# A change to a kernel

A Trainium2 kernel in raw Bass. Each change is traced through the code before it is run; then its result is given, and at the end why.

## The inputs

The reference program's inputs, by name, type and shape:

~~~text
x: float32 [4, 2048, 512]
ctx_768: float32 [4, 77, 384]
L0_xattn_W_text: float32 [512, 512]
L0_xattn_b_text: float32 [512]
L0_xattn_W_audio: float32 [384, 512]
L0_xattn_b_audio: float32 [512]
L0_xattn_W_out: float32 [512, 512]
L0_xattn_b_out: float32 [512]
L0_xattn_g1: float32 [512]
L0_xattn_beta1: float32 [512]
L0_xattn_g2: float32 [512]
L0_xattn_beta2: float32 [512]
L0_xattn_g_out: float32 [512]
L0_xattn_beta_out: float32 [512]
~~~

## The kernel

This version passes the check below. Parts that the changes do not touch are left out, as marked.

~~~python
from contextlib import ExitStack
import concourse.bass as bass
from concourse import mybir
F32 = mybir.dt.float32
F32R = mybir.dt.float32r
ALU = mybir.AluOpType
ACT = mybir.ActivationFunctionType
AX_X = mybir.AxisListType.X
P = 128
EPS = 1e-5
def cross_attention(nc, x, ctx, w_text, b_text, w_audio, b_audio, w_out, b_out,
                    g1, beta1, g2, beta2, g_out, beta_out, out):
    B, L, D = x.shape
    _, S, DA = ctx.shape
    H = w_text.shape[1]
    KD, KA, KH = D // P, DA // P, H // P
    SCALE = float(H) ** -0.5
    assert D == H == 4 * P and DA % P == 0 and S < P
    T = 2
    ROWS = T * P
    STEPS = B * L // ROWS
    PER_BATCH = L // ROWS
    BS = B * S
    KEYS = [(at, min(P, BS - at)) for at in range(0, BS, P)]
    SW = S + 3
    SC = S + 1
    X_AT, X_ROW = 16, D + 32
    B_AT = 512 - P - SW
    QUAD_AT, QUAD_W = B_AT + SW - 1, D + 2
    LIN_B, SCORE_B, NX_B = SW - 1, 0, S
    LIN_A, SCORE_A, NX_A = 0, 1, S + 1
    WIDTH = [SW + D] + [D - k * P + SW for k in range(1, KD)]
    OFFSET = [sum(WIDTH[:k]) for k in range(KD)]
    Y_AT = [OFFSET[0] + SW] + OFFSET[1:]
    COLS = sum(WIDTH)
    FEAT_AT = [OFFSET[0]] + [OFFSET[k] + D - k * P for k in range(1, KD)]
    SCORE_AT = [FEAT_AT[0] + SCORE_B] + [FEAT_AT[k] + SCORE_A for k in range(1, KD)]
    LIN_AT = [FEAT_AT[0] + LIN_B] + [FEAT_AT[k] + LIN_A for k in range(1, KD)]
    NX_AT = [FEAT_AT[0] + NX_B] + [FEAT_AT[k] + NX_A for k in range(1, KD)]
    with ExitStack() as stack:
        def sb(name, shape, dt=F32):
            return stack.enter_context(nc.sbuf_tensor(name, shape, dt))
        def sem(name):
            return stack.enter_context(nc.semaphore(name))
        psT = stack.enter_context(nc.psum_tensor("psT", [P, 512], F32))
        psY = stack.enter_context(nc.psum_tensor("psY", [P, T, 1024], F32))
        psE = stack.enter_context(nc.psum_tensor("psE", [P, 512], F32))
        psO = stack.enter_context(nc.psum_tensor("psO", [P, 512], F32))
        psD = stack.enter_context(nc.psum_tensor("psD", [P, 512], F32))
        B_BANK = (psY[:, 0, 0:512], psY[:, 1, 0:512])
        A_BANK = (psY[:, 0, 512:1024], psY[:, 1, 512:1024])
        ident = sb("ident", [P, P])
# ... lines 53 to 55 left out
        val_lo = sb("val_lo", [S, B, H], F32R)
        score_c = sb("score_c", [P, B, SC])
        score_d = psD[:, 0:BS].rearrange("p (b s) -> p b s", b=B)
        gain = sb("gain", [P, H])
        shift = sb("shift", [P, H])
        neg_half = sb("neg_half", [P, 4])
        xs_rows = sb("xs", [P, B, T, X_ROW])
# ... lines 63 to 65 left out
        sc = sb("sc", [P, B, T, SC])
        sc_part = sb("sc_part", [P, T, SC])
        stat = sb("stat", [P, B, 2 * T])
        stat_eps = sb("stat_eps", [P, B, 2 * T])
        rstd = sb("rstd", [P, B, 2 * T])
        logits = sb("logits", [P, 2, T, S])
        neg_max = sb("neg_max", [P, B, T])
        prob = sb("prob", [P, 2, T, S])
        prob_sum = sb("prob_sum", [P, B, T])
        inv_sum = sb("inv_sum", [P, B, T])
        prob_hi = sb("prob_hi", [S, 2, T * P], F32R)
        prob_lo = sb("prob_lo", [S, 2, T * P], F32R)
        hid = sb("hid", [P, 2, T, H])
        shift2 = sb("shift2", [P, B, T])
        zs = sb("zs", [P, B, T, H])
        waste_dve = sb("waste_dve", [P, 4, H + 32], mybir.dt.bfloat16)
        waste_act = sb("waste_act", [P, 2, H], mybir.dt.bfloat16)
        VECS = (g1, g2, beta2, b_audio, beta1, b_text)
# ... lines 84 to 107 left out
        def borrow(where, n):
            used[where] += n
            assert used[where] <= room[where].shape[1]
            return room[where][:, used[where] - n:used[where]]
# ... lines 112 to 152 left out
        W_BANK = (psT[:], B_BANK[0], psD[:], psO[:])
        V_BANK = (A_BANK[0], A_BANK[1], B_BANK[1], psE[:])
        VAL_BANK = (psT[:], B_BANK[0], A_BANK[1])
        M_BANK = (psD[:], psO[:], A_BANK[0], A_BANK[1])
        C_BANK, D_BANK = psE[:], psD[:]
        x_loaded = [[sem(f"x_loaded{b}{t}") for t in range(T)] for b in range(B)]
        out_stored = [sem(f"out_stored{b}") for b in range(B)]
        xT_psum, x_hi_ready, x_lo_ready = sem("xT_psum"), sem("x_hi_ready"), sem("x_lo_ready")
        projB_psum, proj_psum = sem("projB_psum"), sem("proj_psum")
        part_ready, sc_ready, quad_ready = sem("part_ready"), sem("sc_ready"), sem("quad_ready")
        stat_ready = sem("stat_ready")
        rstd_ready = sem("rstd_ready")
        logits_ready = sem("logits_ready")
        max_ready = sem("max_ready")
        prob_ready = sem("prob_ready")
        inv_ready, probT_psum = sem("inv_ready"), sem("probT_psum")
        prob_hi_ready, prob_lo_ready = sem("prob_hi_ready"), sem("prob_lo_ready")
        mix_psum, hid_ready, sq_ready = sem("mix_psum"), sem("hid_ready"), sem("sq_ready")
        shift2_ready = sem("shift2_ready")
        z_ready, zg_ready, out_ready = sem("z_ready"), sem("zg_ready"), sem("out_ready")
        SHARED = STEPS - 3
        zg_tail, out_tail = sem("zg_tail"), sem("out_tail")
        SEGMENTS = sum(1 for at, w in KEYS for q in range(B) if max(q * S, at) < min((q + 1) * S, at + w))
        f32 = lambda ap: ap.bitcast(F32)
        def pipeline(eng, body):
            for b in range(1, B):
                body(b, 0, lambda lag, b=b: b - lag >= 0)
            with eng.Fori(1, STEPS // B) as i:
                for b in range(B):
                    body(b, i, lambda lag: True)
            for b in range(B):
                body(b, STEPS // B, lambda lag, b=b: b - lag < 0)
        assert T == 2 and B == 4
        def tail(i, b):
            return isinstance(i, int) and (i, b) in ((STEPS // B, 1), (STEPS // B, 2), (STEPS // B, 3))
        def wait_if_positive(eng, s, per, i, const):
            value = per * B * i + const
            if isinstance(i, int) and value <= 0:
                return
            eng.wait_ge(s, value)
        block = stack.enter_context(nc.Block())
        @block.sync
        def _(sp):
            wt_rows = w_text.rearrange("(k p) h -> p k h", p=P)
            for k in range(KD):
                sp.dma_start(wt[:, k, :], wt_rows[:, k, :]).then_inc(wt_loaded[k], 16)
                if k == 1:
                    sp.dma_start(cx, ctx.rearrange("b s d -> s b d")).then_inc(ctx_loaded, 16)
            sp.dma_start(wa[:], w_audio.rearrange("(k p) h -> p k h", p=P)).then_inc(wa_loaded, 16)
            for n, v in enumerate(VECS):
                sp.dma_start(vec_rows[n * KH:(n + 1) * KH, :], v.rearrange("(k p) -> k p", p=P)).then_inc(vec_loaded, 16)
            sp.dma_start(wo, w_out.rearrange("(k p) h -> p k h", p=P)).then_inc(wo_loaded, 16)
            def body(b, i, live):
                if live(0):
                    if isinstance(i, int) and i == 0:
                        if b == 0:
                            sp.wait_ge(wtT_psum, KH)
                            sp.wait_ge(lin_ready, KD)
                        if b == 2:
                            for k in range(KD):
                                at, n = Y_AT[k], D - k * P
                                for buf, made in ((proj_hi, g_hi), (proj_lo, g_lo)):
                                    sp.wait_ge(made, k + 1)
                                    one = f32(buf[:, 0:1, at:at + n])
                                    sp.dma_start(f32(buf[:, 1:B, at:at + n]), one.to_broadcast([P, B - 1, n])).then_inc(t_copied, 16)
                            sp.wait_ge(wo_ready, KH)
                    for t in range(T):
                        wait_if_positive(sp, hid_ready, T, i, T * (b - B) + t + 1)
                        src = x[b, bass.ds(i * ROWS, ROWS), :].rearrange("(p t) d -> p t d", t=T)[:, t, :]
                        sp.dma_start(xs[:, b, t, :], src).then_inc(x_loaded[b][t], 16)
                if isinstance(i, int) and (i, b) == (0, B - 1):
                    for n, (at, w) in enumerate(KEYS):
                        for made, src, dst in ((val_hi_ready, f32(vb_hi), val_hi), (val_lo_ready, vbuf, val_lo)):
                            sp.wait_ge(made, n + 1)
                            for q in range(B):
                                lo, hi = max(q * S, at), min((q + 1) * S, at + w)
                                if lo < hi:
                                    sp.dma_start(f32(dst[lo - q * S:hi - q * S, q, :]), src[lo - at:hi - at, n, :]).then_inc(val_placed, 16)
                if live(5) and not (isinstance(i, int) and B * i + b - 5 >= SHARED):
                    q, j = (b - 5) % B, i + (b - 5) // B
                    wait_if_positive(sp, out_ready, T, i, T * (b - 5) + T)
                    dst = out[q, bass.ds(j * ROWS, ROWS), :].rearrange("(p t) d -> p t d", t=T)
                    sp.dma_start(dst, zs[:, q, :, :]).then_inc(out_stored[q], 16)
            for b in range(B):
                body(b, 0, lambda lag, b=b: b - lag >= 0)
            for b in range(B):
                body(b, 1, lambda lag, b=b: B + b - lag >= 0)
            with sp.Fori(2, STEPS // B) as i:
                for b in range(B):
                    body(b, i, lambda lag: True)
            for k in range(2):
                for b in range(B):
                    body(b, STEPS // B + k, lambda lag, s=k * B + b: lag > 0 and s - lag < 0)
            for q, t, done, count in ((SHARED, 0, out_ready, T * SHARED + 1), (SHARED, 1, out_tail, 1),
                                      (SHARED + 1, 0, out_ready, T * SHARED + 2), (SHARED + 1, 1, out_tail, 2),
                                      (SHARED + 2, 0, out_tail, 3), (SHARED + 2, 1, out_tail, 4)):
                sp.wait_ge(done, count)
                dst = out[q % B, bass.ds(q // B * ROWS, ROWS), :].rearrange("(p t) d -> p t d", t=T)[:, t, :]
                sp.dma_start(dst, zs[:, q % B, t, :]).then_inc(out_stored[q % B], 16)
            for b in range(B):
                sp.wait_ge(out_stored[b], 16 * (PER_BATCH + (1 if b in (SHARED % B, (SHARED + 1) % B, (SHARED + 2) % B) else 0)))
        @block.gpsimd
        def _(pool):
            nc.gpsimd.memset(ident[:], 1.0).then_inc(pool_own, 1)
            nc.gpsimd.memset(mean_of, 1.0 / H).then_inc(ones_ready, 1)
            nc.gpsimd.memset(ones, 1.0).then_inc(ones_ready, 1)
            nc.gpsimd.memset(neg_half[:], -0.5).then_inc(pool_own, 1)
            pool.wait_ge(pool_own, 1)
            nc.gpsimd.affine_select(out=ident[:], in_=ident[:], compare_op=ALU.is_equal, fill=0.0, base=0,
                                    pattern=[[-1, P]], channel_multiplier=1).then_inc(ident_ready, 1)
# ... lines 263 to 280 left out
            for k in range(KH):
                pool.wait_ge(wo_centred, k + 1)
                pool.wait_ge(wo_hi_ready, k + 1)
                nc.gpsimd.tensor_tensor(wo_lo[:, k, :], wo[:, k, :], f32(wo_hi[:, k, :]), ALU.subtract).then_inc(wo_ready, 1)
            pool.wait_ge(osums_ready, KH + 1)
            nc.gpsimd.tensor_scalar(bo_rows[:], bo_rows[:], 1.0, osums[:, KH:KH + 1], ALU.mult, ALU.add).then_inc(bo_ready, 1)
            pool.wait_ge(kvar_ready, 1)
            nc.gpsimd.tensor_tensor(krstd[:, 0:3], kvar[:, 0:3], neg_half[:, 0:3], ALU.pow).then_inc(krstd_ready, 1)
            pool.wait_ge(gs_loaded, 32)
            nc.gpsimd.tensor_scalar(gain[:], gain[:], float(H) ** 0.5, 0.0, ALU.mult, ALU.add).then_inc(gain_ready, 1)
            pool.wait_ge(gain_ready, 1)
            def gain_of(b, i, t):
                wait_if_positive(pool, z_ready, T, i, T * (b - 4) + t + 1)
                nc.gpsimd.tensor_tensor(zs[:, (b - 4) % B, t, :], zs[:, (b - 4) % B, t, :], gain[:], ALU.mult).then_inc(zg_ready, 1)
            def shift_of(b, i, t):
                done = T * (b - 4) + t + 1 - (1 if tail(i, b) and b == 2 else 0)
                wait_if_positive(pool, zg_ready, T, i, done)
                nc.gpsimd.tensor_tensor(zs[:, (b - 4) % B, t, :], zs[:, (b - 4) % B, t, :], shift[:], ALU.add).then_inc(out_ready, 1)
            def body(b, i, live):
                if live(2) or live(4):
                    wait_if_positive(pool, stat_ready, 1, i, b - 1)
                    nc.gpsimd.tensor_tensor(rstd[:, b, :], stat_eps[:, b, :], neg_half[:], ALU.pow).then_inc(rstd_ready, 1)
                if tail(i, b) and b == 3:
                    gain_of(2, i, 0)
                    shift_of(2, i, 0)
                elif live(4):
                    q = (b - 4) % B
                    wait_if_positive(pool, rstd_ready, 1, i, b - 1)
                    nc.gpsimd.tensor_tensor(shift2[:, q, :], sc[:, q, :, S], rstd[:, b, T:2 * T], ALU.mult).then_inc(shift2_ready, 1)
                    if not (tail(i, b) and b == 2):
                        gain_of(b, i, 0)
                        shift_of(b, i, 0)
                    if not tail(i, b):
                        gain_of(b, i, 1)
                        shift_of(b, i, 1)
            pipeline(pool, body)
        @block.scalar
        def _(act):
            act.wait_ge(ones_ready, 1)
            nc.scalar.activation(waste_act[:, 0, 0:1], mean_of[:, 0:1], ACT.Exp).then_inc(act_own, 1)
            def load_row(row, v, loaded):
                act.dma_start(row[:], v.rearrange("(a h) -> a h", a=1).to_broadcast([P, H])).then_inc(loaded, 16)
            nc.scalar.activation(mean_r, mean_of, ACT.Copy).then_inc(mean_r_ready, 1)
            for n, k in enumerate((1, 3)):
                act.wait_ge(wt_loaded[k], 16)
# ... lines 326 to 364 left out
            def value_hi(n):
                w = KEYS[n][1]
                act.wait_ge(val_ready, n + 1)
                nc.scalar.activation(vb_hi[0:w, n, :], vbuf[0:w, n, :], ACT.Copy).then_inc(val_hi_ready, 1)
# ... lines 369 to 385 left out
            def hi_part(b, i, t):
                wait_if_positive(act, xT_psum, T, i, T * b + t + 1)
                wait_if_positive(act, proj_psum, T, i, T * (b - 2) + t + 1)
                nc.scalar.activation(x_hi[:, b % 2, t, :], psT[:], ACT.Copy).then_inc(x_hi_ready, 1)
            def square(b, i, t):
                q = (b - 3) % B
                wait_if_positive(act, hid_ready, T, i, T * (b - 3) + t + 1)
                wait_if_positive(act, sq_ready, T, i, T * (b - 4) + t + 1)
                nc.scalar.activation(waste_act[:, t, :], hid[:, (b - 3) % 2, t, :], ACT.Square,
                                     bias=sc[:, q, t, S:S + 1],
                                     accum_out=stat[:, (b + 1) % B, T + t:T + t + 1]).then_inc(sq_ready, 1)
            def normalise(b, i, t):
                q = (b - 4) % B
                wait_if_positive(act, shift2_ready, 1, i, b - 3)
                stored = i + (b - 4) // B
                if t == 0 and (not isinstance(stored, int) or stored > 0):
                    act.wait_ge(out_stored[q], 16 * stored)
                nc.scalar.activation(zs[:, q, t, :], hid[:, b % 2, t, :], ACT.Identity,
                                     bias=shift2[:, q, t:t + 1], scale=rstd[:, b, T + t:T + t + 1]).then_inc(z_ready, 1)
            def exponentials(b, i):
                q = (b - 2) % B
                wait_if_positive(act, max_ready, 1, i, b - 1)
                wait_if_positive(act, probT_psum, 1, i, b - 3)
                for t in range(T):
                    nc.scalar.activation(prob[:, b % 2, t, :], logits[:, b % 2, t, :], ACT.Exp,
                                         bias=neg_max[:, q, t:t + 1],
                                         accum_out=prob_sum[:, q, t:t + 1]).then_inc(prob_ready, 1)
            def body(b, i, live):
                if tail(i, b) and b == 3:
                    return
                if tail(i, b) and b == 1:
                    square(b, i, 0)
                if tail(i, b) and b == 2:
                    square(b, i, 0)
                    square(b, i, 1)
                if live(0):
                    hi_part(b, i, 0)
                if live(4) and not (tail(i, b) and b == 1):
                    normalise(b, i, 0)
                if live(2):
                    exponentials(b, i)
                if live(4) and not (tail(i, b) and b == 1):
                    normalise(b, i, 1)
                if live(0):
                    hi_part(b, i, 1)
                if live(2):
                    wait_if_positive(act, probT_psum, 1, i, b - 1)
                    wait_if_positive(act, mix_psum, T, i, T * (b - 4) + T)
                    nc.scalar.activation(prob_hi[:, b % 2, :], psE[0:S, 0:T * P], ACT.Copy).then_inc(prob_hi_ready, 1)
                if tail(i, b) and b == 1:
                    square(b, i, 1)
                    normalise(b, i, 0)
                    normalise(b, i, 1)
                elif live(3) and not tail(i, b):
                    square(b, i, 0)
                    square(b, i, 1)
            for t in range(T):
                hi_part(0, 0, t)
            pipeline(act, body)
        @block.vector
        def _(dve):
            own = [0]
            def link(ins):
                own[0] += 1
                ins.then_inc(dve_own, 1)
                dve.wait_ge(dve_own, own[0])
# ... lines 452 to 551 left out
            def lo_part(b, i, t):
                wait_if_positive(dve, x_hi_ready, T, i, T * b + t + 1)
                nc.vector.tensor_tensor(x_lo[:, b % 2, t, :], psT[:], f32(x_hi[:, b % 2, t, :]),
                                        ALU.subtract).then_inc(x_lo_ready, 1)
            def part_of_scores(b, i, t):
                q = (b - 1) % B
                wait_if_positive(dve, projB_psum, T, i, T * (b - 1) + t + 1)
                nc.vector.tensor_tensor(sc_part[:, t, :], psY[:, t, B_AT:B_AT + SC], score_c[:, q, :], ALU.add).then_inc(part_ready, 1)
            def scores_and_quad(b, i, t):
                q = (b - 1) % B
                wait_if_positive(dve, proj_psum, T, i, T * (b - 1) + t + 1)
                wait_if_positive(dve, part_ready, T, i, T * (b - 1) + t + 1)
                at = 512 + D - P + SCORE_A
                nc.vector.tensor_tensor(sc[:, q, t, :], psY[:, t, at:at + SC], sc_part[:, t, :], ALU.add).then_inc(sc_ready, 1)
                nc.vector.tensor_tensor_reduce(out=waste_dve[:, t, 0:QUAD_W], in0=psY[:, t, QUAD_AT:QUAD_AT + QUAD_W],
                                               in1=xs_rows[:, q, t, X_AT - 1:X_AT + D + 1], scale=1.0, scalar=sums[:, 6:7],
                                               op0=ALU.mult, op1=ALU.add,
                                               accum_out=stat[:, (b + 1) % B, t:t + 1]).then_inc(quad_ready, 1)
            def guard(b, i, live):
                if live(2):
                    wait_if_positive(dve, quad_ready, T, i, T * (b - 2) + T)
                wait_if_positive(dve, sq_ready, T, i, T * (b - 4) + T)
                nc.vector.tensor_scalar(stat_eps[:, b, :], stat[:, b, :], H * EPS, H * EPS, ALU.add, ALU.max).then_inc(stat_ready, 1)
            def residual(b, i, t):
                q = (b - 3) % B
                wait_if_positive(dve, mix_psum, T, i, T * (b - 3) + t + 1)
                wait_if_positive(dve, inv_ready, 1, i, b - 2)
                nc.vector.scalar_tensor_tensor(hid[:, (b - 3) % 2, t, :], psO[:], inv_sum[:, q, t:t + 1],
                                               xs[:, q, t, :], ALU.mult, ALU.add).then_inc(hid_ready, 1)
            def body(b, i, live):
                q = (b - 2) % B
                if live(2) or live(4):
                    guard(b, i, live)
                if live(3):
                    residual(b, i, 0)
                if live(1):
                    part_of_scores(b, i, 0)
                if live(2):
                    wait_if_positive(dve, rstd_ready, 1, i, b - 1)
                    wait_if_positive(dve, sc_ready, T, i, T * (b - 2) + T)
                    wait_if_positive(dve, prob_ready, T, i, T * (b - 4) + T)
                    for t in range(T):
                        nc.vector.scalar_tensor_tensor(logits[:, b % 2, t, :], sc[:, q, t, 0:S], rstd[:, b, t:t + 1],
                                                       score_d[:, q, :], ALU.mult, ALU.add).then_inc(logits_ready, 1)
                    wait_if_positive(dve, logits_ready, T, i, T * (b - 2) + T)
                    nc.vector.reduce_max(neg_max[:, q, :], logits[:, b % 2, :, :], axis=AX_X, negate=True).then_inc(max_ready, 1)
                if live(0):
                    lo_part(b, i, 0)
                if live(1):
                    scores_and_quad(b, i, 0)
                if live(3):
                    residual(b, i, 1)
                if live(0):
                    lo_part(b, i, 1)
                if live(2):
                    wait_if_positive(dve, prob_ready, T, i, T * (b - 2) + T)
                    nc.vector.reciprocal(inv_sum[:, q, :], prob_sum[:, q, :]).then_inc(inv_ready, 1)
                    wait_if_positive(dve, prob_hi_ready, 1, i, b - 1)
                    nc.vector.tensor_tensor(prob_lo[:, b % 2, :], psE[0:S, 0:T * P], f32(prob_hi[:, b % 2, :]),
                                            ALU.subtract).then_inc(prob_lo_ready, 1)
                if live(1):
                    part_of_scores(b, i, 1)
                    scores_and_quad(b, i, 1)
                if tail(i, b) and b == 1:
                    tail_gain(SHARED)
                    tail_shift(SHARED, 1)
                if tail(i, b) and b == 2:
                    last_gain(0)
                    last_gain(1)
                    tail_gain(SHARED + 1)
                if tail(i, b) and b == 3:
                    tail_shift(SHARED + 1, 4)
                    last_scale(0)
                    last_scale(1)
            LAST = STEPS - 1
            def tail_gain(q):
                dve.wait_ge(z_ready, T * q + T)
                nc.vector.tensor_tensor(zs[:, q % B, 1, :], zs[:, q % B, 1, :], gain[:], ALU.mult).then_inc(zg_tail, 1)
            def tail_shift(q, gains):
                dve.wait_ge(zg_tail, gains)
                nc.vector.tensor_tensor(zs[:, q % B, 1, :], zs[:, q % B, 1, :], shift[:], ALU.add).then_inc(out_tail, 1)
            def last_gain(t):
                dve.wait_ge(out_stored[LAST % B], 16 * (PER_BATCH - 1))
                dve.wait_ge(hid_ready, T * LAST + t + 1)
                nc.vector.scalar_tensor_tensor(zs[:, LAST % B, t, :], hid[:, LAST % 2, t, :], sc[:, LAST % B, t, S:S + 1],
                                               gain[:], ALU.add, ALU.mult).then_inc(zg_tail, 1)
            def last_scale(t):
                dve.wait_ge(rstd_ready, STEPS + 2)
                nc.vector.scalar_tensor_tensor(zs[:, LAST % B, t, :], zs[:, LAST % B, t, :], rstd[:, LAST % B, T + t:T + t + 1], shift[:],
                                               ALU.mult, ALU.add).then_inc(out_tail, 1)
            for t in range(T):
                lo_part(0, 0, t)
            dve.wait_ge(cd_psum, 1)
            nc.vector.tensor_copy(score_c[:, :, 0:S], C_BANK[:, 0:BS].rearrange("p (b s) -> p b s", b=B)).then_inc(cd_ready, 1)
            dve.wait_ge(cd_psum, 2)
            dve.wait_ge(cd_ready, 1)
            pipeline(dve, body)
        @block.tensor
        def _(pe):
            def parts3(a_hi, a_lo, b_hi, b_lo):
                return (a_hi, b_hi), (a_hi, b_lo), (a_lo, b_hi)
            def keep_busy(count):
                for n in range(count):
                    nc.tensor.matmul(B_BANK[1][:, 0:P], ident[:], ident[:], start=True, stop=True)
# ... lines 656 to 734 left out
            def transpose_x(b, i, t):
                pe.wait_ge(x_loaded[b][t], 16 * (i + 1))
                wait_if_positive(pe, x_lo_ready, T, i, T * b + t)
                for k in range(KD):
                    last = nc.tensor.transpose(psT[:, k * P:(k + 1) * P], xs[:, b, t, k * P:(k + 1) * P], ident[:])
                last.then_inc(xT_psum, 1)
            transpose_x(0, 0, 0)
            pe.wait_ge(pick_ready, 2)
            pe.wait_ge(cd_rows_ready, 1)
            nc.tensor.matmul(C_BANK[:, 0:BS], pick[:, 0, :], cd_rows[:], start=True, stop=True).then_inc(cd_psum, 1)
            pe.wait_ge(m_lo, 1)
            nc.tensor.matmul(D_BANK[:, 0:BS], pick[:, 1, :], cd_rows[:], start=True, stop=True).then_inc(cd_psum, 1)
            pe.wait_ge(m_lo, KD)
            pe.wait_ge(lin_lo_ready, KD)
            transpose_x(0, 0, 1)
            PASSES = [(a, w, k) for k in (1, 0, 2, 3) for a, w in parts3(x_hi, x_lo, proj_hi, proj_lo)]
            def project(b, i, t):
                q, par = (b - 1) % B, (b - 1) % 2
                if isinstance(i, int) and (i, b, t) == (0, 2, 0):
                    pe.wait_ge(t_copied, 2 * 16 * KD)
                wait_if_positive(pe, x_lo_ready, T, i, T * (b - 1) + t + 1)
                wait_if_positive(pe, quad_ready, T, i, T * (b - 2) + t + 1)
                for n, (part, w) in enumerate(parts3(x_hi, x_lo, proj_hi, proj_lo)):
                    last = nc.tensor.matmul(psY[:, t, B_AT:512], part[:, par, t, 0:P], w[:, q, 0:SW + P],
                                            start=(n == 0), stop=(n == 2))
                last.then_inc(projB_psum, 1)
                for n, (part, w, k) in enumerate(PASSES):
                    at, n0 = (SW + P, D - P) if k == 0 else (OFFSET[k], WIDTH[k])
                    to = 512 + max(k - 1, 0) * P
                    last = nc.tensor.matmul(psY[:, t, to:to + n0], part[:, par, t, k * P:(k + 1) * P],
                                            w[:, q, at:at + n0], start=(n == 0), stop=(n == len(PASSES) - 1))
                last.then_inc(proj_psum, 1)
            def mix(b, i, t, lag):
                q = (b - lag) % B
                wait_if_positive(pe, prob_lo_ready, 1, i, b - lag + 1)
                if isinstance(i, int) and (i, b, t) == (0, 2, 0):
                    pe.wait_ge(val_placed, 2 * 16 * SEGMENTS)
                wait_if_positive(pe, hid_ready, T, i, T * (b - lag) + t)
                for n, (pr, v) in enumerate(((prob_hi, val_hi), (prob_hi, val_lo), (prob_lo, val_hi))):
                    last = nc.tensor.matmul(psO[:], pr[:, (b - lag) % 2, t * P:(t + 1) * P], v[:, q, :],
                                            start=(n == 0), stop=(n == 2))
                last.then_inc(mix_psum, 1)
            def body(b, i, live):
                if live(0):
                    transpose_x(b, i, 0)
                if live(1):
                    project(b, i, 0)
                if live(3):
                    mix(b, i, 1, 3)
                if live(0):
                    transpose_x(b, i, 1)
                if live(2):
                    wait_if_positive(pe, prob_ready, T, i, T * (b - 2) + T)
                    wait_if_positive(pe, prob_lo_ready, 1, i, b - 2)
                    for t in range(T):
                        last = nc.tensor.transpose(psE[0:S, t * P:(t + 1) * P], prob[:, b % 2, t, :], ident[:])
                    last.then_inc(probT_psum, 1)
                if live(1):
                    project(b, i, 1)
                if live(2):
                    mix(b, i, 0, 2)
            pipeline(pe, body)
_PRE = "L0_xattn_"
_INS = ["x", "ctx_768"] + [_PRE + n for n in ("W_text", "b_text", "W_audio", "b_audio", "W_out", "b_out",
                                              "g1", "beta1", "g2", "beta2", "g_out", "beta_out")]
def kernel(**inputs):
# ... lines 801 to 806 left out
    for name in _INS:
        a = _np.ascontiguousarray(inputs[name])
        arrays[f"in_{name}_dram"] = a
        args.append(nc.dram_tensor(f"in_{name}_dram", a.shape, _mybir.dt.from_np(a.dtype), kind="ExternalInput").ap())
    shape = inputs["x"].shape
    args.append(nc.dram_tensor("out_dram", shape, _mybir.dt.float32, kind="ExternalOutput").ap())
# ... lines 813 to 816 left out
~~~

## The check

Each version is built for the chip and then run in the instruction-level simulator with its race detector on. The run must end, and the outputs must be finite and agree with the reference within bounds. A version can fail by a data race, a semaphore race, a deadlock, NaN or inf, wrong values, a read of memory that it has not written, or a refusal by the build. The simulator fills memory that was never written with NaN and refuses most reads of bytes that still belong to an earlier tile.

## Change 1, to the kernel above

~~~diff
--- before.py
+++ after.py
@@ -56,6 +56,7 @@
         val_lo = sb("val_lo", [S, B, H], F32R)
         score_c = sb("score_c", [P, B, SC])
         score_d = psD[:, 0:BS].rearrange("p (b s) -> p b s", b=B)
+        floor = psD[:, BS:BS + 2 * T]
         gain = sb("gain", [P, H])
         shift = sb("shift", [P, H])
         neg_half = sb("neg_half", [P, 4])
@@ -170,21 +171,22 @@
         mix_psum, hid_ready, sq_ready = sem("mix_psum"), sem("hid_ready"), sem("sq_ready")
         shift2_ready = sem("shift2_ready")
         z_ready, zg_ready, out_ready = sem("z_ready"), sem("zg_ready"), sem("out_ready")
-        SHARED = STEPS - 3
-        zg_tail, out_tail = sem("zg_tail"), sem("out_tail")
+        LAST = STEPS - 1
+        GAIN_P, SHIFT_P, MIX_P = A_BANK[0], B_BANK[0], A_BANK[1]
+        params_ready, gained_ready, out_tail = sem("params_ready"), sem("gained_ready"), sem("out_tail")
         SEGMENTS = sum(1 for at, w in KEYS for q in range(B) if max(q * S, at) < min((q + 1) * S, at + w))
         f32 = lambda ap: ap.bitcast(F32)
-        def pipeline(eng, body):
+        def pipeline(eng, body, first):
             for b in range(1, B):
                 body(b, 0, lambda lag, b=b: b - lag >= 0)
-            with eng.Fori(1, STEPS // B) as i:
+            for k in range(1, first):
+                for b in range(B):
+                    body(b, k, lambda lag, s=k * B + b: s - lag >= 0)
+            with eng.Fori(first, STEPS // B) as i:
                 for b in range(B):
                     body(b, i, lambda lag: True)
-            for b in range(B):
-                body(b, STEPS // B, lambda lag, b=b: b - lag < 0)
+            body(0, STEPS // B, lambda lag: lag > 0)
         assert T == 2 and B == 4
-        def tail(i, b):
-            return isinstance(i, int) and (i, b) in ((STEPS // B, 1), (STEPS // B, 2), (STEPS // B, 3))
         def wait_if_positive(eng, s, per, i, const):
             value = per * B * i + const
             if isinstance(i, int) and value <= 0:
@@ -228,9 +230,9 @@
                                 lo, hi = max(q * S, at), min((q + 1) * S, at + w)
                                 if lo < hi:
                                     sp.dma_start(f32(dst[lo - q * S:hi - q * S, q, :]), src[lo - at:hi - at, n, :]).then_inc(val_placed, 16)
-                if live(5) and not (isinstance(i, int) and B * i + b - 5 >= SHARED):
-                    q, j = (b - 5) % B, i + (b - 5) // B
-                    wait_if_positive(sp, out_ready, T, i, T * (b - 5) + T)
+                if live(6):
+                    q, j = (b - 6) % B, i + (b - 6) // B
+                    wait_if_positive(sp, out_ready, T, i, T * (b - 6) + T)
                     dst = out[q, bass.ds(j * ROWS, ROWS), :].rearrange("(p t) d -> p t d", t=T)
                     sp.dma_start(dst, zs[:, q, :, :]).then_inc(out_stored[q], 16)
             for b in range(B):
@@ -240,17 +242,16 @@
             with sp.Fori(2, STEPS // B) as i:
                 for b in range(B):
                     body(b, i, lambda lag: True)
-            for k in range(2):
-                for b in range(B):
-                    body(b, STEPS // B + k, lambda lag, s=k * B + b: lag > 0 and s - lag < 0)
-            for q, t, done, count in ((SHARED, 0, out_ready, T * SHARED + 1), (SHARED, 1, out_tail, 1),
-                                      (SHARED + 1, 0, out_ready, T * SHARED + 2), (SHARED + 1, 1, out_tail, 2),
-                                      (SHARED + 2, 0, out_tail, 3), (SHARED + 2, 1, out_tail, 4)):
+            for b in range(3):
+                body(b, STEPS // B, lambda lag: lag > 3)
+            for q, t, done, count in ((LAST - 2, 0, out_ready, T * (LAST - 2) + 1), (LAST - 2, 1, out_tail, 1),
+                                      (LAST - 1, 0, out_tail, 2), (LAST, 0, out_tail, 3), (LAST, 1, out_tail, 4),
+                                      (LAST - 1, 1, out_ready, T * (LAST - 2) + 2)):
                 sp.wait_ge(done, count)
                 dst = out[q % B, bass.ds(q // B * ROWS, ROWS), :].rearrange("(p t) d -> p t d", t=T)[:, t, :]
                 sp.dma_start(dst, zs[:, q % B, t, :]).then_inc(out_stored[q % B], 16)
             for b in range(B):
-                sp.wait_ge(out_stored[b], 16 * (PER_BATCH + (1 if b in (SHARED % B, (SHARED + 1) % B, (SHARED + 2) % B) else 0)))
+                sp.wait_ge(out_stored[b], 16 * (PER_BATCH + (1 if b >= B - 3 else 0)))
         @block.gpsimd
         def _(pool):
             nc.gpsimd.memset(ident[:], 1.0).then_inc(pool_own, 1)
@@ -289,31 +290,50 @@
             pool.wait_ge(gs_loaded, 32)
             nc.gpsimd.tensor_scalar(gain[:], gain[:], float(H) ** 0.5, 0.0, ALU.mult, ALU.add).then_inc(gain_ready, 1)
             pool.wait_ge(gain_ready, 1)
-            def gain_of(b, i, t):
-                wait_if_positive(pool, z_ready, T, i, T * (b - 4) + t + 1)
-                nc.gpsimd.tensor_tensor(zs[:, (b - 4) % B, t, :], zs[:, (b - 4) % B, t, :], gain[:], ALU.mult).then_inc(zg_ready, 1)
-            def shift_of(b, i, t):
-                done = T * (b - 4) + t + 1 - (1 if tail(i, b) and b == 2 else 0)
-                wait_if_positive(pool, zg_ready, T, i, done)
-                nc.gpsimd.tensor_tensor(zs[:, (b - 4) % B, t, :], zs[:, (b - 4) % B, t, :], shift[:], ALU.add).then_inc(out_ready, 1)
+            def gain_of(b, i, t, lag):
+                q = (b - lag) % B
+                wait_if_positive(pool, z_ready, T, i, T * (b - lag) + t + 1)
+                nc.gpsimd.tensor_tensor(zs[:, q, t, :], zs[:, q, t, :], gain[:], ALU.mult).then_inc(zg_ready, 1)
+            def shift_of(b, i, t, lag):
+                q = (b - lag) % B
+                wait_if_positive(pool, zg_ready, T, i, T * (b - lag) + t + 1)
+                nc.gpsimd.tensor_tensor(zs[:, q, t, :], zs[:, q, t, :], shift[:], ALU.add).then_inc(out_ready, 1)
             def body(b, i, live):
                 if live(2) or live(4):
                     wait_if_positive(pool, stat_ready, 1, i, b - 1)
                     nc.gpsimd.tensor_tensor(rstd[:, b, :], stat_eps[:, b, :], neg_half[:], ALU.pow).then_inc(rstd_ready, 1)
-                if tail(i, b) and b == 3:
-                    gain_of(2, i, 0)
-                    shift_of(2, i, 0)
-                elif live(4):
+                if live(4):
                     q = (b - 4) % B
                     wait_if_positive(pool, rstd_ready, 1, i, b - 1)
                     nc.gpsimd.tensor_tensor(shift2[:, q, :], sc[:, q, :, S], rstd[:, b, T:2 * T], ALU.mult).then_inc(shift2_ready, 1)
-                    if not (tail(i, b) and b == 2):
-                        gain_of(b, i, 0)
-                        shift_of(b, i, 0)
-                    if not tail(i, b):
-                        gain_of(b, i, 1)
-                        shift_of(b, i, 1)
-            pipeline(pool, body)
+                if live(5):
+                    gain_of(b, i, 1, 5)
+                    shift_of(b, i, 1, 5)
+                if live(4):
+                    gain_of(b, i, 0, 4)
+                    shift_of(b, i, 0, 4)
+            pipeline(pool, body, 2)
+            def root(n, q, at, w):
+                pool.wait_ge(stat_ready, n)
+                nc.gpsimd.tensor_tensor(rstd[:, q, at:at + w], stat_eps[:, q, at:at + w], neg_half[:, 0:w], ALU.pow).then_inc(rstd_ready, 1)
+            def mean_shift(n, j):
+                pool.wait_ge(rstd_ready, n)
+                nc.gpsimd.tensor_tensor(shift2[:, j % B, :], sc[:, j % B, :, S], rstd[:, j % B, T:2 * T], ALU.mult).then_inc(shift2_ready, 1)
+            root(STEPS, (LAST + 2) % B, 0, 2 * T)
+            mean_shift(STEPS, LAST - 2)
+            gain_of(1, STEPS // B, 1, 5)
+            shift_of(1, STEPS // B, 1, 5)
+            gain_of(1, STEPS // B, 0, 4)
+            shift_of(1, STEPS // B, 0, 4)
+            root(STEPS + 1, (LAST - 1) % B, T, T)
+            mean_shift(STEPS + 1, LAST - 1)
+            for t in range(T):
+                root(STEPS + 2 + t, LAST % B, T + t, 1)
+            q = (LAST - 1) % B
+            pool.wait_ge(z_ready, T * (LAST - 2) + 2)
+            nc.gpsimd.tensor_tensor(zs[:, q, 1, :], zs[:, q, 1, :], gain[:], ALU.mult).then_inc(zg_ready, 1)
+            pool.wait_ge(zg_ready, T * (LAST - 2) + 2)
+            nc.gpsimd.tensor_tensor(zs[:, q, 1, :], zs[:, q, 1, :], shift[:], ALU.add).then_inc(out_ready, 1)
         @block.scalar
         def _(act):
             act.wait_ge(ones_ready, 1)
@@ -410,38 +430,45 @@
                     nc.scalar.activation(prob[:, b % 2, t, :], logits[:, b % 2, t, :], ACT.Exp,
                                          bias=neg_max[:, q, t:t + 1],
                                          accum_out=prob_sum[:, q, t:t + 1]).then_inc(prob_ready, 1)
+            def prob_round(b, i):
+                wait_if_positive(act, probT_psum, 1, i, b - 1)
+                wait_if_positive(act, mix_psum, T, i, T * (b - 4) + T)
+                nc.scalar.activation(prob_hi[:, b % 2, :], psE[0:S, 0:T * P], ACT.Copy).then_inc(prob_hi_ready, 1)
             def body(b, i, live):
-                if tail(i, b) and b == 3:
-                    return
-                if tail(i, b) and b == 1:
-                    square(b, i, 0)
-                if tail(i, b) and b == 2:
-                    square(b, i, 0)
-                    square(b, i, 1)
                 if live(0):
                     hi_part(b, i, 0)
-                if live(4) and not (tail(i, b) and b == 1):
+                if live(3):
+                    square(b, i, 0)
+                if live(4):
                     normalise(b, i, 0)
                 if live(2):
                     exponentials(b, i)
-                if live(4) and not (tail(i, b) and b == 1):
-                    normalise(b, i, 1)
                 if live(0):
                     hi_part(b, i, 1)
                 if live(2):
-                    wait_if_positive(act, probT_psum, 1, i, b - 1)
-                    wait_if_positive(act, mix_psum, T, i, T * (b - 4) + T)
-                    nc.scalar.activation(prob_hi[:, b % 2, :], psE[0:S, 0:T * P], ACT.Copy).then_inc(prob_hi_ready, 1)
-                if tail(i, b) and b == 1:
+                    prob_round(b, i)
+                if live(3):
                     square(b, i, 1)
-                    normalise(b, i, 0)
+                if live(4):
                     normalise(b, i, 1)
-                elif live(3) and not tail(i, b):
-                    square(b, i, 0)
-                    square(b, i, 1)
             for t in range(T):
                 hi_part(0, 0, t)
-            pipeline(act, body)
+            pipeline(act, body, 1)
+            END = STEPS // B
+            act.wait_ge(quad_ready, T * LAST + 1)
+            nc.scalar.activation(GAIN_P, gain[:], ACT.Copy).then_inc(params_ready, 1)
+            nc.scalar.activation(SHIFT_P, shift[:], ACT.Copy).then_inc(params_ready, 1)
+            normalise(1, END, 0)
+            exponentials(1, END)
+            prob_round(1, END)
+            for b in (1, 2):
+                for t in range(T):
+                    square(b, END, t)
+            q = (LAST - 1) % B
+            act.wait_ge(shift2_ready, STEPS - 1)
+            act.wait_ge(out_stored[q], 16 * (PER_BATCH - 1))
+            nc.scalar.activation(zs[:, q, 1, :], hid[:, (LAST - 1) % 2, 1, :], ACT.Identity, bias=shift2[:, q, 1:2],
+                                 scale=rstd[:, q, T + 1:T + 2]).then_inc(z_ready, 1)
         @block.vector
         def _(dve):
             own = [0]
@@ -571,81 +598,100 @@
                 if live(2):
                     wait_if_positive(dve, quad_ready, T, i, T * (b - 2) + T)
                 wait_if_positive(dve, sq_ready, T, i, T * (b - 4) + T)
-                nc.vector.tensor_scalar(stat_eps[:, b, :], stat[:, b, :], H * EPS, H * EPS, ALU.add, ALU.max).then_inc(stat_ready, 1)
-            def residual(b, i, t):
+                nc.vector.scalar_tensor_tensor(stat_eps[:, b, :], stat[:, b, :], H * EPS, floor, ALU.add, ALU.max).then_inc(stat_ready, 1)
+            psO_all = psO[:]
+            def residual(b, i, t, mixed=psO_all):
                 q = (b - 3) % B
                 wait_if_positive(dve, mix_psum, T, i, T * (b - 3) + t + 1)
                 wait_if_positive(dve, inv_ready, 1, i, b - 2)
-                nc.vector.scalar_tensor_tensor(hid[:, (b - 3) % 2, t, :], psO[:], inv_sum[:, q, t:t + 1],
+                wait_if_positive(dve, z_ready, T, i, T * (b - 5) + t + 1 if mixed is psO_all else T * (b - 5) + t)
+                nc.vector.scalar_tensor_tensor(hid[:, (b - 3) % 2, t, :], mixed, inv_sum[:, q, t:t + 1],
                                                xs[:, q, t, :], ALU.mult, ALU.add).then_inc(hid_ready, 1)
+            def shifted_logits(b, i):
+                q = (b - 2) % B
+                wait_if_positive(dve, rstd_ready, 1, i, b - 1)
+                wait_if_positive(dve, sc_ready, T, i, T * (b - 2) + T)
+                wait_if_positive(dve, prob_ready, T, i, T * (b - 4) + T)
+                for t in range(T):
+                    nc.vector.scalar_tensor_tensor(logits[:, b % 2, t, :], sc[:, q, t, 0:S], rstd[:, b, t:t + 1],
+                                                   score_d[:, q, :], ALU.mult, ALU.add).then_inc(logits_ready, 1)
+                wait_if_positive(dve, logits_ready, T, i, T * (b - 2) + T)
+                nc.vector.reduce_max(neg_max[:, q, :], logits[:, b % 2, :, :], axis=AX_X, negate=True).then_inc(max_ready, 1)
+            def inverse_sum(b, i):
+                q = (b - 2) % B
+                wait_if_positive(dve, prob_ready, T, i, T * (b - 2) + T)
+                nc.vector.reciprocal(inv_sum[:, q, :], prob_sum[:, q, :]).then_inc(inv_ready, 1)
+            def prob_rest(b, i):
+                wait_if_positive(dve, prob_hi_ready, 1, i, b - 1)
+                nc.vector.tensor_tensor(prob_lo[:, b % 2, :], psE[0:S, 0:T * P], f32(prob_hi[:, b % 2, :]),
+                                        ALU.subtract).then_inc(prob_lo_ready, 1)
             def body(b, i, live):
-                q = (b - 2) % B
                 if live(2) or live(4):
                     guard(b, i, live)
                 if live(3):
                     residual(b, i, 0)
+                if live(0):
+                    lo_part(b, i, 0)
+                if live(2):
+                    shifted_logits(b, i)
                 if live(1):
                     part_of_scores(b, i, 0)
-                if live(2):
-                    wait_if_positive(dve, rstd_ready, 1, i, b - 1)
-                    wait_if_positive(dve, sc_ready, T, i, T * (b - 2) + T)
-                    wait_if_positive(dve, prob_ready, T, i, T * (b - 4) + T)
-                    for t in range(T):
-                        nc.vector.scalar_tensor_tensor(logits[:, b % 2, t, :], sc[:, q, t, 0:S], rstd[:, b, t:t + 1],
-                                                       score_d[:, q, :], ALU.mult, ALU.add).then_inc(logits_ready, 1)
-                    wait_if_positive(dve, logits_ready, T, i, T * (b - 2) + T)
-                    nc.vector.reduce_max(neg_max[:, q, :], logits[:, b % 2, :, :], axis=AX_X, negate=True).then_inc(max_ready, 1)
-                if live(0):
-                    lo_part(b, i, 0)
-                if live(1):
                     scores_and_quad(b, i, 0)
                 if live(3):
                     residual(b, i, 1)
                 if live(0):
                     lo_part(b, i, 1)
                 if live(2):
-                    wait_if_positive(dve, prob_ready, T, i, T * (b - 2) + T)
-                    nc.vector.reciprocal(inv_sum[:, q, :], prob_sum[:, q, :]).then_inc(inv_ready, 1)
-                    wait_if_positive(dve, prob_hi_ready, 1, i, b - 1)
-                    nc.vector.tensor_tensor(prob_lo[:, b % 2, :], psE[0:S, 0:T * P], f32(prob_hi[:, b % 2, :]),
-                                            ALU.subtract).then_inc(prob_lo_ready, 1)
+                    inverse_sum(b, i)
+                    prob_rest(b, i)
                 if live(1):
                     part_of_scores(b, i, 1)
                     scores_and_quad(b, i, 1)
-                if tail(i, b) and b == 1:
-                    tail_gain(SHARED)
-                    tail_shift(SHARED, 1)
-                if tail(i, b) and b == 2:
-                    last_gain(0)
-                    last_gain(1)
-                    tail_gain(SHARED + 1)
-                if tail(i, b) and b == 3:
-                    tail_shift(SHARED + 1, 4)
-                    last_scale(0)
-                    last_scale(1)
-            LAST = STEPS - 1
-            def tail_gain(q):
-                dve.wait_ge(z_ready, T * q + T)
-                nc.vector.tensor_tensor(zs[:, q % B, 1, :], zs[:, q % B, 1, :], gain[:], ALU.mult).then_inc(zg_tail, 1)
-            def tail_shift(q, gains):
-                dve.wait_ge(zg_tail, gains)
-                nc.vector.tensor_tensor(zs[:, q % B, 1, :], zs[:, q % B, 1, :], shift[:], ALU.add).then_inc(out_tail, 1)
-            def last_gain(t):
-                dve.wait_ge(out_stored[LAST % B], 16 * (PER_BATCH - 1))
-                dve.wait_ge(hid_ready, T * LAST + t + 1)
-                nc.vector.scalar_tensor_tensor(zs[:, LAST % B, t, :], hid[:, LAST % 2, t, :], sc[:, LAST % B, t, S:S + 1],
-                                               gain[:], ALU.add, ALU.mult).then_inc(zg_tail, 1)
-            def last_scale(t):
-                dve.wait_ge(rstd_ready, STEPS + 2)
-                nc.vector.scalar_tensor_tensor(zs[:, LAST % B, t, :], zs[:, LAST % B, t, :], rstd[:, LAST % B, T + t:T + t + 1], shift[:],
+            def gained(j, t):
+                q = j % B
+                dve.wait_ge(params_ready, 2)
+                dve.wait_ge(hid_ready, T * j + t + 1)
+                dve.wait_ge(out_stored[q], 16 * (PER_BATCH - 1))
+                nc.vector.scalar_tensor_tensor(zs[:, q, t, :], hid[:, j % 2, t, :], sc[:, q, t, S:S + 1], GAIN_P,
+                                               ALU.add, ALU.mult).then_inc(gained_ready, 1)
+            def scaled(j, t, roots, gains):
+                q = j % B
+                dve.wait_ge(rstd_ready, roots)
+                dve.wait_ge(gained_ready, gains)
+                nc.vector.scalar_tensor_tensor(zs[:, q, t, :], zs[:, q, t, :], rstd[:, q, T + t:T + t + 1], SHIFT_P,
                                                ALU.mult, ALU.add).then_inc(out_tail, 1)
+            def late_guard(j, at, w, squares):
+                dve.wait_ge(sq_ready, squares)
+                nc.vector.scalar_tensor_tensor(stat_eps[:, j % B, at:at + w], stat[:, j % B, at:at + w], H * EPS, floor[:, 0:w],
+                                               ALU.add, ALU.max).then_inc(stat_ready, 1)
             for t in range(T):
                 lo_part(0, 0, t)
             dve.wait_ge(cd_psum, 1)
             nc.vector.tensor_copy(score_c[:, :, 0:S], C_BANK[:, 0:BS].rearrange("p (b s) -> p b s", b=B)).then_inc(cd_ready, 1)
             dve.wait_ge(cd_psum, 2)
             dve.wait_ge(cd_ready, 1)
-            pipeline(dve, body)
+            link(nc.vector.memset(floor, H * EPS))
+            pipeline(dve, body, 2)
+            END = STEPS // B
+            guard(1, END, lambda lag: True)
+            residual(1, END, 0)
+            shifted_logits(1, END)
+            residual(1, END, 1)
+            gained(LAST - 2, 1)
+            inverse_sum(1, END)
+            prob_rest(1, END)
+            gained(LAST - 1, 0)
+            residual(2, END, 0)
+            late_guard(LAST - 1, T, T, T * LAST)
+            residual(2, END, 1, MIX_P)
+            scaled(LAST - 2, 1, STEPS, 1)
+            gained(LAST, 0)
+            late_guard(LAST, T, 1, T * LAST + 1)
+            gained(LAST, 1)
+            late_guard(LAST, T + 1, 1, T * LAST + 2)
+            scaled(LAST - 1, 0, STEPS + 1, 2)
+            scaled(LAST, 0, STEPS + 2, 3)
+            scaled(LAST, 1, STEPS + 3, 4)
         @block.tensor
         def _(pe):
             def parts3(a_hi, a_lo, b_hi, b_lo):
@@ -748,7 +794,13 @@
             pe.wait_ge(lin_lo_ready, KD)
             transpose_x(0, 0, 1)
             PASSES = [(a, w, k) for k in (1, 0, 2, 3) for a, w in parts3(x_hi, x_lo, proj_hi, proj_lo)]
-            def project(b, i, t):
+            def transpose_prob(b, i):
+                wait_if_positive(pe, prob_ready, T, i, T * (b - 2) + T)
+                wait_if_positive(pe, prob_lo_ready, 1, i, b - 2)
+                for t in range(T):
+                    last = nc.tensor.transpose(psE[0:S, t * P:(t + 1) * P], prob[:, b % 2, t, :], ident[:])
+                last.then_inc(probT_psum, 1)
+            def project(b, i, t, between=None):
                 q, par = (b - 1) % B, (b - 1) % 2
                 if isinstance(i, int) and (i, b, t) == (0, 2, 0):
                     pe.wait_ge(t_copied, 2 * 16 * KD)
@@ -759,19 +811,21 @@
                                             start=(n == 0), stop=(n == 2))
                 last.then_inc(projB_psum, 1)
                 for n, (part, w, k) in enumerate(PASSES):
+                    if n == 3 and between is not None:
+                        between(b, i)
                     at, n0 = (SW + P, D - P) if k == 0 else (OFFSET[k], WIDTH[k])
                     to = 512 + max(k - 1, 0) * P
                     last = nc.tensor.matmul(psY[:, t, to:to + n0], part[:, par, t, k * P:(k + 1) * P],
                                             w[:, q, at:at + n0], start=(n == 0), stop=(n == len(PASSES) - 1))
                 last.then_inc(proj_psum, 1)
-            def mix(b, i, t, lag):
+            def mix(b, i, t, lag, mixed=psO[:]):
                 q = (b - lag) % B
                 wait_if_positive(pe, prob_lo_ready, 1, i, b - lag + 1)
                 if isinstance(i, int) and (i, b, t) == (0, 2, 0):
                     pe.wait_ge(val_placed, 2 * 16 * SEGMENTS)
                 wait_if_positive(pe, hid_ready, T, i, T * (b - lag) + t)
                 for n, (pr, v) in enumerate(((prob_hi, val_hi), (prob_hi, val_lo), (prob_lo, val_hi))):
-                    last = nc.tensor.matmul(psO[:], pr[:, (b - lag) % 2, t * P:(t + 1) * P], v[:, q, :],
+                    last = nc.tensor.matmul(mixed, pr[:, (b - lag) % 2, t * P:(t + 1) * P], v[:, q, :],
                                             start=(n == 0), stop=(n == 2))
                 last.then_inc(mix_psum, 1)
             def body(b, i, live):
@@ -783,17 +837,18 @@
                     mix(b, i, 1, 3)
                 if live(0):
                     transpose_x(b, i, 1)
-                if live(2):
-                    wait_if_positive(pe, prob_ready, T, i, T * (b - 2) + T)
-                    wait_if_positive(pe, prob_lo_ready, 1, i, b - 2)
-                    for t in range(T):
-                        last = nc.tensor.transpose(psE[0:S, t * P:(t + 1) * P], prob[:, b % 2, t, :], ident[:])
-                    last.then_inc(probT_psum, 1)
                 if live(1):
-                    project(b, i, 1)
+                    project(b, i, 1, transpose_prob if live(2) else None)
                 if live(2):
                     mix(b, i, 0, 2)
-            pipeline(pe, body)
+            pipeline(pe, body, 1)
+            END = STEPS // B
+            mix(1, END, 1, 3)
+            pe.wait_ge(quad_ready, T * STEPS)
+            keep_busy(8)
+            transpose_prob(1, END)
+            mix(1, END, 0, 2)
+            mix(2, END, 1, 3, MIX_P)
 _PRE = "L0_xattn_"
 _INS = ["x", "ctx_768"] + [_PRE + n for n in ("W_text", "b_text", "W_audio", "b_audio", "W_out", "b_out",
                                               "g1", "beta1", "g2", "beta2", "g_out", "beta_out")]
~~~

### Trace

1. The diff by hunk.
 - `floor` names psD columns BS..BS+3.
 - `LAST`, `GAIN_P`=psY bank A0, `SHIFT_P`=B0 and `MIX_P`=A1 appear. `params_ready` and `gained_ready` are added; `zg_tail`, `SHARED` and `tail` go.
 - `pipeline` takes `first` and ends with one body at step STEPS.
 - SP stores at lag 6, with a new final store list.
 - GpSimd applies gain and shift to t=1 at lag 5, with an explicit tail.
 - ScalarE splits squares and normalises, and its tail copies gain and shift to PSUM.
 - VectorE's guard reads `floor`, residual waits on `z_ready`, and there is a new tail.
 - TensorE moves the prob transpose inside `project`, and its tail uses `keep_busy` and `MIX_P`.

2. `floor`: `assert ... S < P` gives BS ≤ 508, so BS+4 ≤ 512 fits. psD's last TensorE write is the D_BANK matmul. VectorE waits `cd_psum` 2 before `link(nc.vector.memset(floor, H * EPS))`, and `link` waits for completion before the first guard. The guard's inputs are `stat` (SBUF) and `floor` (PSUM): one PSUM tensor, as the Trainium skill's PSUM page requires. (stat+HEPS) max HEPS is the old value.

3. Pipeline. Let s = B*i+b. The bodies cover s=1..3, then unrolled s=4..7 where first=2, the loop, then s=STEPS with every lag except 0. At s=4 on GpSimd, `live(5)` is 4-5 < 0, so it is skipped. ScalarE and TensorE use lags up to 4 and may loop from s=4. VectorE's `T*(b-5)+t+1` at s=4 is at most 0 and is skipped; at s=8 it is positive.

4. GpSimd counts: (0,0) at s=4, (0,1) then (1,0) at s=5. So (j,t) has number 2j+t+1 in `zg_ready` and `out_ready`, matching the waits. SP at s waits `out_ready` 2(s-6)+2, finished by GpSimd at s-1. ScalarE's normalise(j,0) waits for the store of j-4, issued by SP at s=j+2. No cycle.

5. Is `hid` overwritten while ScalarE reads it? residual(j,t) overwrites step j-2's half and waits `z_ready` 2(j-2)+t+1. normalise(j-2,t) runs in ScalarE's body s-1, after square(j-2,t). The half is free, and the wait points to an earlier body.

6. Middle trip s, for a cycle.
 - VectorE: guard needs squares of s-4 (ScalarE s-1). residual 0 needs TensorE's mix at s-1. lo_part 0 needs hi_part 0, first in ScalarE's body. Logits need the root for s, fed by the guard.
 - GpSimd's work before that root needs normalises from body s-1.
 - TensorE: transpose 0, project 0, mix(s-3,1) after residual 0, transpose 1 after lo_part 0, project 1.
 - `between` needs exponentials(s-2), which need only the maximum and earlier transposes. prob_round then feeds prob_rest, and mix(s-2,0) follows.
 
 It all advances.

7. Does `between` disturb project's accumulation? It falls after three passes into bank A1, while transposes write psE. The PSUM page limits first_mm clearing to the output's own bank. `last` is local in `transpose_prob`, and project's `last` is reassigned by later passes. psE reuse still waits `prob_lo_ready` s-2.

8. Does moving logits ahead of the scores break `sc` reuse? The score of step j+4 overwrites slot j%4 at s=j+5. Logits there have waited `rstd_ready` j+4, the root of s=j+5, queued behind shift2(j). GpSimd cores are not barriered, but each takes its instructions in order and completion needs all eight, so shift2(j) is complete. Square(j) is covered by the guard's `sq_ready`. Slot reuse is safe.

9. Parameter banks. ScalarE waits `quad_ready` 2*LAST+1, the quad of (LAST,0), last reader of B0 and A0; its scores came earlier on VectorE, whose next operation starts after the pipe empties. TensorE's remaining project uses B1 and A1. `gain` and `shift` reach ScalarE through `shift2_ready`, since GpSimd waited `gs_loaded` 32 and `gain_ready` before any such work; the loads themselves are left out. `gained` waits `params_ready` 2.

10. `keep_busy` writes B1 and `MIX_P` writes A1, both after `quad_ready` 2*STEPS, every quad. psO stays protected: mix(LAST,0) waits `hid_ready` 2*LAST. Only residual(LAST,1) reads `MIX_P`, after `mix_psum` 2*LAST+2.

11. Tail counts. Guard at s gives `stat_ready` s-1: STEPS at s=STEPS+1. Late guards give STEPS+1, +2, +3. Roots wait these and raise `rstd_ready` to the same values. shift2 for LAST-2 is STEPS-2, for LAST-1 STEPS-1, as ScalarE waits. `z_ready`: (LAST-2,0) is 2(LAST-2)+1 and (LAST-1,1) the next, as GpSimd waits. Late squares are 2*LAST, +1, +2. `gained_ready` and `out_tail` both run (LAST-2,1), (LAST-1,0), (LAST,0), (LAST,1), matching `scaled` and SP's list.

12. Slots: LAST%4=3, so LAST-2 uses 1 and LAST-1 uses 2. GpSimd's tail root q is (LAST+2)%4=1, holding LAST's quad and LAST-2's squares. `hid` parity is 1, 0, 1, and prob parity for LAST is 1. These agree.

13. Does residual(LAST,1) overwrite hid[1,1] too soon? (LAST-2,1) has no ScalarE normalise; its wait is 2(LAST-2)+1. That instruction follows square(LAST-2,1) on ScalarE, while VectorE's reader `gained(LAST-2,1)` comes before `inverse_sum(1, END)`, whose `inv_ready` the residual waits for. Covered.

14. Tail cycle: guard(STEPS+1), GpSimd root and shift2, normalise(LAST-2,0), exponentials, transpose_prob, prob_round, prob_rest, mix(LAST,0), residual, late squares, late guards, roots, scaled. `gained` needs only stores of LAST-6, LAST-5 and LAST-4; SP issues these before blocking on the final list, and GpSimd finishes LAST-4 at s=STEPS. No cycle.

15. Stores: SP's loop and three extra bodies cover through LAST-3; the list adds six halves. Final counts: slot 0 PER_BATCH, slots 1..3 PER_BATCH+1, matching `b >= B - 3`. Waits at 16*(PER_BATCH-1) precede production of the half-stores, or, for `gained(LAST-2, 1)` against the half-store of (LAST-2,0), normalise(LAST-2,0) has already waited for the same count before that half is made, so the next increments cannot stand in for them; the two halves are waited for only together.

16. No fault is found. The riskiest new access is residual(LAST,1) overwriting hid[1,1] with the weakened wait; it closes by ScalarE queue order and by the residual's wait on `inv_ready`, raised after `gained(LAST-2, 1)`. The forecast is a pass, with doubt left for the long tail.

Verdict before the run: it passes the check (chance of passing: 86 in 100).

### Result

The version passed the check.

## Why change 1 passed

A near version deadlocked:

~~~text
DeadlockException: Deadlock detected!
simulate(): machine quiescent with 10 timeline(s) still parked — deadlock:
  Core 0: DVE waits for ACT, ACT waits for DVE.
  The program has branches, so an instruction said to be still to come may never run.
  Core 0: DVE is stuck at I-1480 (TensorScalarPtr, kernel.py:607): z_ready (Sem204) is 59 and must be >= 60. ACT I-829 (Activation, kernel.py:470) would add 1, but comes 3 instructions after I-825, where ACT is stuck.
  Core 0: ACT is stuck at I-825 (EventSemaphore, just before kernel.py:414): hid_ready (Sem201) is 63 and must be >= 64. DVE I-1480 (TensorScalarPtr, kernel.py:607) would add 1, but DVE is stuck at it.
[cut]
~~~

From that version to this one:

~~~diff
--- before.py
+++ after.py
@@ -600,9 +600,10 @@
                 wait_if_positive(dve, sq_ready, T, i, T * (b - 4) + T)
                 nc.vector.scalar_tensor_tensor(stat_eps[:, b, :], stat[:, b, :], H * EPS, floor, ALU.add, ALU.max).then_inc(stat_ready, 1)
-            def residual(b, i, t, mixed=psO[:]):
+            psO_all = psO[:]
+            def residual(b, i, t, mixed=psO_all):
                 q = (b - 3) % B
                 wait_if_positive(dve, mix_psum, T, i, T * (b - 3) + t + 1)
                 wait_if_positive(dve, inv_ready, 1, i, b - 2)
-                wait_if_positive(dve, z_ready, T, i, T * (b - 5) + t + 1)
+                wait_if_positive(dve, z_ready, T, i, T * (b - 5) + t + 1 if mixed is psO_all else T * (b - 5) + t)
                 nc.vector.scalar_tensor_tensor(hid[:, (b - 3) % 2, t, :], mixed, inv_sum[:, q, t:t + 1],
                                                xs[:, q, t, :], ALU.mult, ALU.add).then_inc(hid_ready, 1)
~~~

The version holds because the last residual waits for a count already reachable. In `residual(2, END, 1, MIX_P)` the old wait is 2·STEPS-4 and the new one 2·STEPS-5. The message's 60 fits STEPS = 32, so LAST = 31, and the new wait is 59.

Count 59 comes from `normalise(1, END, 0)`, which ScalarE issues before its four late squares. Count 60 comes from the closing `activation` on step LAST-1, t=1, after them. Square (LAST,1) needs `hid_ready` 64, which this very residual supplies. The near version therefore closed a cycle: VectorE I-1480 held at `z_ready` 59 against 60, ScalarE I-825 at `hid_ready` 63 against 64, with the missing increment at I-829, three instructions later. The conditional on `mixed is psO_all` breaks it.

The smaller wait leaves `hid[:, 1, 1]` covered. Its old content, step LAST-2, has no ScalarE normalise. Its square is covered by `guard(1, END, ...)`, which waits `sq_ready` 60, and its other reader, `gained(LAST-2, 1)`, by the residual's wait on `inv_ready`, which `inverse_sum(1, END)` raises after it on VectorE.

The rule comes from the code and the message: a wait must not need an increment queued behind an instruction that waits for the waiter's own result. Neither version has a chip run shown.

The trace in hindsight. The forecast was right. Step 13 decided it: it finds the lowered wait 2(LAST-2)+1, which recounts to 59. It argues the overwrite but not the cycle that 60 would cause, and step 14's chain leaves this wait out.

Step 9 is false in "next operation starts after the pipe empties": the Trainium skill's VectorE page adds that a next op that is not held starts earlier. In-order issue and the wait on the later quad remain as cover there. Step 14's "`gained` needs only stores" is too narrow: `gained` also waits `params_ready` 2 and `hid_ready`. Step 15's "precede production" is not enforced for ScalarE's closing wait on slot 2: nothing orders it before the half-store of (LAST-1,0). The conclusion stands, because `gained(LAST-1, 0)` has already waited for the same count before that half is made.

Counts rechecked in steps 4, 8, 10, 11, 14 and 15 agree. Step 9 says the loads of `gain` and `shift` are left out; step 2's account of psD also has left-out earlier users. The simulator pass settles the doubt over the long tail's waits, in the simulator.

To carry over. When a drained tail reuses a per-iteration helper while skipping or reordering some producers, recount each wait in that helper and check that the increment it needs is not queued behind something waiting for the helper's result.
